# A change to a kernel

A Trainium2 kernel in raw Bass. Each change is traced through the code before it is run; then its result is given, and at the end why.

## The inputs

From the reference program:

~~~python
kernel_name = 'mk_adj_preln_d2_adj_128_8f1b4a'
~~~

The reference program's inputs, by name, type and shape:

~~~text
x: float32 [16, 1024, 128]
adj: float32 [1024, 1024]
L0_gnn_weight: float32 [128, 128]
L0_gnn_bias: float32 [128]
L1_gnn_w3_w: float32 [128, 256]
L1_gnn_w3_b: float32 [128]
L1_gnn_u3_w: float32 [128, 128]
L1_gnn_u3_b: float32 [128]
L1_gnn_w4_w: float32 [128, 256]
L1_gnn_w4_b: float32 [128]
L1_gnn_w5_w: float32 [128, 256]
L1_gnn_w5_b: float32 [128]
L1_gnn_u5_w: float32 [128, 128]
L1_gnn_u5_b: float32 [128]
~~~

## The kernel

This version passes the check below. Parts that the changes do not touch are left out, as marked.

~~~python
import concourse.bass as bass
from concourse import mybir
from contextlib import ExitStack
def gnn_kernel(nc, x, adj, w0, b0, w3, b3, u3, c3, w4, b4, w5, b5, u5, c5, out):
    F32 = mybir.dt.float32
    F32R = mybir.dt.float32r
    F16 = mybir.dt.float16
    I32 = mybir.dt.int32
    ACT = mybir.ActivationFunctionType
    ALU = mybir.AluOpType
    BATCHES, NODES, D = x.shape
    P = 128
    BLOCKS = NODES // P
    HALF = NODES // 2
    HB = BLOCKS // 2
    PAIRS = BATCHES // 2
    STEPS = 5
    ROUNDS = 2 + 2 * STEPS
    QS = 2 * STEPS
    END = STEPS - 1
    AHEAD = 2
    EPS = 1e-5
    SCALE16 = 4096.0
    TOP_EXP = 15
    M_SCALE = 2.0 ** -26
    M_EXP = TOP_EXP + 12 - 26 - TOP_EXP
    EXP_UNIT = float(1 << 23)
    LEAST_EXP = 37.0
    NEWTON_STEPS = 3
    MOMENT_OPS = 6 + 4 * NEWTON_STEPS
    RSQRT_GUESS = float(0x5F3759DF)
# ... lines 32 to 35 left out
    with ctx:
        def sb(name, shape, dt=F32):
            return ctx.enter_context(nc.sbuf_tensor(name, shape, dt))
        def two(name, shape, dt=F32):
            return [sb(f"{name}_{s}", shape, dt) for s in range(2)]
        def bank(name):
            return ctx.enter_context(nc.psum_tensor(name, [P, HALF], F32))
        def sem(name):
            return ctx.enter_context(nc.semaphore(name))
# ... lines 45 to 56 left out
        m_inv = sb("m_inv", [P, 1])
        l0_inv = sb("l0_inv", [P, 1])
        L0, WZ, WR, WV, UZR, UV = range(6)
        w_raw = sb("w_raw", [P, 6, D])
        w_hi = sb("w_hi", [P, 6, D], F16)
        w_lo = sb("w_lo", [P, 6, D], F16)
        w_max = sb("w_max", [P, 5])
        u5_max = sb("u5_max", [P, 1])
        w_exp = sb("w_exp", [P, 4], I32)
        w_scale = sb("w_scale", [P, 4])
        w_inv = sb("w_inv", [P, 4])
        BZ, BR, BV = range(3)
        bias_in = sb("bias_in", [P, 5])
        bias = sb("bias", [P, 3])
        b0_rows = sb("b0_rows", [P, D])
        x_in = two("x_in", [P, BLOCKS, D])
        x1 = two("x1", [P, BLOCKS, D])
# ... lines 74 to 81 left out
        h16_hi = two("h16_hi", [P, NODES], F16)
        h16_lo = two("h16_lo", [P, NODES], F16)
# ... lines 84 to 87 left out
        rstd = two("rstd", [P, BLOCKS])
        var_eps = two("var_eps", [P, BLOCKS])
        newton = two("newton", [P, BLOCKS])
        shift = two("shift", [P, BLOCKS])
        m_hi = sb("m_hi", [P, NODES], F16)
        m_lo = sb("m_lo", [P, NODES], F16)
        hu = sb("hu", [P, NODES])
        rh = sb("rh", [P, NODES])
# ... lines 96 to 100 left out
        ps_v = [bank("ps_v0"), bank("ps_v1")]
        ps_u = [bank("ps_u0"), bank("ps_u1")]
        ps_r = [bank("ps_r0"), bank("ps_r1")]
# ... lines 104 to 113 left out
        w_op = sem("w_op")
# ... lines 115 to 129 left out
        first_hi_in = [[sem(f"first_hi_in{s}{k}") for k in range(2)] for s in range(2)]
        first_lo_in = [[sem(f"first_lo_in{s}{k}") for k in range(2)] for s in range(2)]
# ... lines 132 to 135 left out
        z_done = sem("z_done")
# ... lines 137 to 141 left out
        hu_copied = sem("hu_copied")
        r_ready = sem("r_ready")
        z_ready = sem("z_ready")
        rh_hi_done = sem("rh_hi_done")
        cand_ready = sem("cand_ready")
# ... lines 147 to 149 left out
        nh_lo_done = sem("nh_lo_done")
        ny_lo_done = sem("ny_lo_done")
        r_sum = sem("r_sum")
        z_sum = sem("z_sum")
        rh_done = sem("rh_done")
        rh_lo_done = sem("rh_lo_done")
        diff_done = sem("diff_done")
# ... lines 157 to 160 left out
        out_ready = sem("out_ready")
        stats_done = [sem(f"stats_done{layer}") for layer in range(2)]
        y1_ready = sem("y1_ready")
        y0_ready = sem("y0_ready")
        h_first_done = sem("h_first_done")
        x_biased = sem("x_biased")
        y_layer0_ready = sem("y_layer0_ready")
        moment_asked = sem("moment_asked")
        moment_op = [sem(f"moment_op{layer}") for layer in range(2)]
        def cols(half):
            return slice(half * HALF, (half + 1) * HALF)
        def blks(half):
            return slice(half * HB, (half + 1) * HB)
        def flat(t, half):
            return t[:, blks(half), :].rearrange("p b d -> p (b d)")
        def all_rounds(eng, layer, step):
            def middle(p):
                step(p, 0, 0)
                step(p, 0, 1)
                with eng.Fori(0, STEPS - 2) as i:
                    step(p, 1 + i, 0)
                    step(p, 1 + i, 1)
            for slot in range(2):
                layer(0, slot)
            with eng.Fori(0, PAIRS - 1) as p:
                middle(p)
                for slot in range(2):
                    step(p, END, slot)
                    layer(p + 1, slot)
            middle(PAIRS - 1)
            for slot in range(2):
                step(PAIRS - 1, END, slot)
        def is_start(p):
            return type(p) is int and p == 0
        def is_final(p):
            return type(p) is int and p == PAIRS - 1
        def is_first(t):
            return type(t) is int and t == 0
        def is_end(t):
            return type(t) is int and t == END
        def layer_before(p, t, slot):
            if is_first(t) and slot == 0:
                return p, 1
            if is_end(t) and slot == 1 and not is_final(p):
                return p + 1, 0
            return None
        def n_step(p, t, slot):
            return QS * p + (2 * t + slot)
        def n_layer(p, slot):
            return 2 * p + slot
        def g_step(p, t, slot):
            late = 1 if is_end(t) and slot == 1 and not is_final(p) else 0
            return ROUNDS * p + (2 + late + 2 * t + slot)
        def g_layer(p, slot):
            return slot if is_start(p) else ROUNDS * (p - 1) + (2 + 2 * END + 1 + 2 * slot)
        def moments(e, p, layer, slot):
            n, op = n_layer(p, slot), moment_op[layer]
            c = MOMENT_OPS * n
            st, v, t, r, g = stats[slot], var_eps[slot], newton[slot], rstd[slot], gap[slot]
            def wait_apart(done):
                e.wait_ge(op, c + done)
                if e is nc.gpsimd:
                    e.sem_inc(moment_asked, 1)
            e.wait_ge(stats_done[layer], n + 1)
            e.tensor_tensor(mean[slot][:, :], st[:, :, 1], st[:, :, 4], op=ALU.add)
            e.tensor_tensor(g[:, :], st[:, :, 1], st[:, :, 4], op=ALU.subtract)
            e.tensor_tensor(v[:, :], st[:, :, 2], st[:, :, 5], op=ALU.add).then_inc(op, 1)
            e.wait_ge(op, c + 1)
            e.tensor_tensor(g[:, :], g[:, :], g[:, :], op=ALU.mult)
            e.tensor_scalar(mean[slot][:, :], mean[slot][:, :], -0.5, None, ALU.mult)
            e.tensor_scalar(v[:, :], v[:, :], 1.0 / D, EPS, ALU.mult, ALU.add).then_inc(op, 1)
            wait_apart(2)
            e.tensor_scalar(g[:, :], g[:, :], 0.25, None, ALU.mult).then_inc(op, 1)
            e.wait_ge(op, c + 3)
            e.tensor_tensor(v[:, :], v[:, :], g[:, :], op=ALU.add).then_inc(op, 1)
            wait_apart(4)
            e.tensor_scalar(r[:, :].bitcast(I32), v[:, :].bitcast(I32), -0.5, RSQRT_GUESS, ALU.mult, ALU.add)
            e.tensor_scalar(g[:, :], v[:, :], 0.5, None, ALU.mult).then_inc(op, 1)
            for k in range(NEWTON_STEPS):
                last_by = SCALE16 if k == NEWTON_STEPS - 1 else 1.0
                e.wait_ge(op, c + 4 * k + 5)
                e.tensor_tensor(t[:, :], r[:, :], r[:, :], op=ALU.mult).then_inc(op, 1)
                e.wait_ge(op, c + 4 * k + 6)
                if e is nc.vector:
                    e.scalar_tensor_tensor(out=t[:, :], in0=t[:, :], scalar=-last_by, in1=g[:, :],
                                           op0=ALU.mult, op1=ALU.mult).then_inc(op, 1)
                    e.wait_ge(op, c + 4 * k + 7)
                    e.scalar_tensor_tensor(out=r[:, :], in0=t[:, :], scalar=1.5 * last_by, in1=r[:, :],
                                           op0=ALU.add, op1=ALU.mult).then_inc(op, 2)
                    continue
                e.tensor_tensor(t[:, :], t[:, :], g[:, :], op=ALU.mult).then_inc(op, 1)
                wait_apart(4 * k + 7)
                e.tensor_scalar(t[:, :], t[:, :], -last_by, 1.5 * last_by, ALU.mult, ALU.add).then_inc(op, 1)
                e.wait_ge(op, c + 4 * k + 8)
                e.tensor_tensor(r[:, :], r[:, :], t[:, :], op=ALU.mult).then_inc(op, 1)
            e.wait_ge(op, c + MOMENT_OPS - 1)
            e.tensor_tensor(shift[slot][:, :], mean[slot][:, :], r[:, :], op=ALU.mult).then_inc(op, 1)
# ... lines 258 to 293 left out
            def layer(p, slot):
                if not is_start(p):
                    turn(p - 1, END, slot, n_step(p - 1, END, slot))
                if slot == 1:
                    turn_first(p, 0)
                    if not is_start(p):
                        store(p - 1, 1)
            def step(p, t, slot):
                if layer_before(p, t, slot) is None:
                    turn(p, t if slot == 1 else 0, 1 - slot, n_step(p, t, slot) - 1)
                if is_end(t) and slot == 1:
                    store(p, 0)
                if is_first(t) and not is_final(p):
                    sp.wait_ge(nh_lo_done, 2 * n_layer(p, slot) + 2)
                    load_x(p + 1, slot)
                if is_first(t) and slot == 0:
                    turn_first(p, 1)
# ... lines 311 to 315 left out
        def _(pool):
# ... lines 317 to 321 left out
            def layernorm0(p, slot):
                moments(nc.gpsimd, p, 0, slot)
                pool.wait_ge(moment_op[0], MOMENT_OPS * (n_layer(p, slot) + 1))
                pool.wait_ge(stored[slot], 16 * p if not is_start(p) else 16)
                pool.sem_inc(moment_asked, 1)
                for b in range(BLOCKS):
                    last = nc.gpsimd.tensor_scalar(y[slot][:, b, :], x_in[slot][:, b, :], rstd[slot][:, b:b + 1],
                                                   shift[slot][:, b:b + 1], ALU.mult, ALU.add)
                last.then_inc(y_layer0_ready, 1)
            def bias_x(p, slot):
                pool.wait_ge(y_layer0_ready, n_layer(p, slot) + 1)
                pool.sem_inc(moment_asked, 1)
                nc.gpsimd.tensor_tensor(x_in[slot][:, :, :], x_in[slot][:, :, :],
                                        b0_rows[:, :].unsqueeze(1).to_broadcast([P, BLOCKS, D]), op=ALU.add
                                        ).then_inc(x_biased, 1)
            def normalise1(p, slot):
                n = n_layer(p, slot)
                pool.wait_ge(moment_op[1], MOMENT_OPS * (n + 1))
                pool.sem_inc(moment_asked, 1)
                for b in range(HB):
                    last = nc.gpsimd.tensor_scalar(x_in[slot][:, b, :], x1[slot][:, b, :], rstd[slot][:, b:b + 1],
                                                   shift[slot][:, b:b + 1], ALU.mult, ALU.add)
                last.then_inc(y0_ready, 1)
            def layernorm1(p, slot):
                moments(nc.gpsimd, p, 1, slot)
                normalise1(p, slot)
                for b in range(HB, BLOCKS):
                    last = nc.gpsimd.tensor_scalar(x_in[slot][:, b, :], x1[slot][:, b, :], rstd[slot][:, b:b + 1],
                                                   shift[slot][:, b:b + 1], ALU.mult, ALU.add)
                last.then_inc(y1_ready, 1)
            def first_h(p, slot):
                for half in range(2):
                    pool.wait_ge(first_hi_in[slot][half], 16 * (p + 1))
                    pool.wait_ge(first_lo_in[slot][half], 16 * (p + 1))
                pool.sem_inc(moment_asked, 1)
                nc.gpsimd.tensor_tensor(h[slot][:, :], h16_hi[slot][:, :], h16_lo[slot][:, :], op=ALU.add
                                        ).then_inc(h_first_done, 1)
            def scale_weights():
                Z, R, V, U = range(4)
                pool.wait_ge(top_ready, 1)
                pool.wait_ge(w_maxed, 1)
                nc.gpsimd.tensor_scalar(u5_max[:, :], w_max[:, 4:5], 1.0 / SCALE16, None, ALU.mult)
                nc.gpsimd.tensor_scalar(w_max[:, V:V + 1], w_max[:, V:V + 1], m_inv[:, :], 1.0, ALU.mult, ALU.mult
                                        ).then_inc(w_op, 1)
                pool.wait_ge(w_op, 1)
                nc.gpsimd.tensor_scalar(w_max[:, V:V + 1], w_max[:, V:V + 1], u5_max[:, :], None, ALU.max
                                        ).then_inc(w_op, 1)
                pool.wait_ge(w_op, 2)
                nc.gpsimd.tensor_scalar(w_exp[:, :], w_max[:, 0:4].bitcast(I32), 1.0 / EXP_UNIT, LEAST_EXP,
                                        ALU.mult, ALU.max).then_inc(w_op, 1)
                pool.wait_ge(w_op, 3)
                nc.gpsimd.tensor_scalar(w_scale[:, :].bitcast(I32), w_exp[:, :], -EXP_UNIT,
                                        (254 + TOP_EXP) * EXP_UNIT, ALU.mult, ALU.add)
                nc.gpsimd.tensor_scalar(w_inv[:, :].bitcast(I32), w_exp[:, :], EXP_UNIT, -TOP_EXP * EXP_UNIT,
                                        ALU.mult, ALU.add).then_inc(w_op, 1)
                pool.wait_ge(w_op, 4)
                nc.gpsimd.tensor_scalar(w_inv[:, Z:R + 1], w_inv[:, Z:R + 1], m_inv[:, :], 1.0, ALU.mult, ALU.mult)
                nc.gpsimd.tensor_scalar(w_inv[:, U:U + 1], w_inv[:, U:U + 1], 1.0 / SCALE16, 1.0, ALU.mult, ALU.mult)
                for w, by, also in ((WZ, Z, 1.0), (WR, R, 1.0), (WV, V, m_inv[:, :]), (UZR, U, 1.0),
                                    (UV, V, 1.0 / SCALE16)):
                    last = nc.gpsimd.tensor_scalar(w_raw[:, w, :], w_raw[:, w, :], w_scale[:, by:by + 1], also,
                                                   ALU.mult, ALU.mult)
                last.then_inc(w_scaled, 1)
            layernorm0(0, 0)
            scale_weights()
            layernorm0(0, 1)
            pool.wait_ge(b0_in, 16)
            for slot in range(2):
                bias_x(0, slot)
            normalise1(0, 0)
            with pool.Fori(0, PAIRS - 1) as p:
                first_h(p, 0)
                normalise1(p, 1)
                first_h(p, 1)
                for slot in range(2):
                    layernorm0(p + 1, slot)
                    bias_x(p + 1, slot)
                layernorm1(p + 1, 0)
            first_h(PAIRS - 1, 0)
            normalise1(PAIRS - 1, 1)
            first_h(PAIRS - 1, 1)
        @block.tensor
        def _(pe):
            pe.wait_ge(ident_done, 2)
# ... lines 406 to 431 left out
            def big(half, blocks, slot, a_hi, a_lo, hi_ready, lo_ready):
                for k in blocks:
                    if half == 0 and k % HB == 0:
                        pe.wait_ge(*hi_ready[k // HB])
                        pe.wait_ge(*lo_ready[k // HB])
                    for n, (a, b) in enumerate(((a_hi, adj_hi), (a_hi, adj_lo), (a_lo, adj_hi))):
                        last = nc.tensor.matmul(ps_m[half][:, :], a[slot][:, k, :], b[:, k, cols(half)],
                                                start=(k == 0 and n == 0), stop=(k == BLOCKS - 1 and n == 2))
                if blocks[-1] == BLOCKS - 1:
                    last.then_inc(big_done, 1)
# ... lines 442 to 450 left out
                else:
                    big(half, blocks, slot, nh_hi, nh_lo, [(s, 16 * (STEPS * p + t)) for s in turned_hi[slot]],
                        [(s, 16 * (STEPS * p + t)) for s in turned_lo[slot]])
            def product(bank_out, w, a_hi, a_lo, half, start=True, stop=True):
                c = cols(half)
                nc.tensor.matmul(bank_out[:, :], w_hi[:, w, :], a_hi[:, c], start=start, stop=False)
                nc.tensor.matmul(bank_out[:, :], w_hi[:, w, :], a_lo[:, c], start=False, stop=False)
                return nc.tensor.matmul(bank_out[:, :], w_lo[:, w, :], a_hi[:, c], start=False, stop=stop)
            def transpose_h(slot, half, done):
                for k in range(HB):
                    c = (half * HB + k) * P
                    last = nc.tensor.transpose(ps_v[half][:, k * P:(k + 1) * P], h[slot][:, c:c + P], ident[:, :])
                last.then_inc(done, 1)
            def layer_out(p, slot):
                g, n = g_layer(p, slot), n_layer(p, slot)
# ... lines 466 to 477 left out
            def finish_candidate(q):
                for half in range(2):
                    pe.wait_ge(rh_hi_done, 2 * q + half + 1)
                    pe.wait_ge(rh_lo_done, 2 * q + half + 1)
                    product(ps_v[half], UV, rh_hi, rh_lo, half, start=False).then_inc(v_done, 1)
# ... lines 483 to 506 left out
            def step(p, t, slot):
# ... lines 508 to 519 left out
                if before is not None:
                    pe.wait_ge(x1_ready, 2 * n_layer(*before) + 2)
                else:
                    pe.wait_ge(z_sum, q)
                    pe.wait_ge(r_sum, 2 * q)
                if is_first(t):
                    pe.wait_ge(w_hi_done, 2)
                    pe.wait_ge(w_lo_done, 2)
                    for half in range(2):
                        pe.wait_ge(first_hi_in[slot][half], 16 * (p + 1))
                        pe.wait_ge(first_lo_in[slot][half], 16 * (p + 1))
                else:
                    pe.wait_ge(h16_lo_done, 2 * (q - 1))
                for half in range(2):
                    product(ps_u[half], UZR, h16_hi[slot], h16_lo[slot], half).then_inc(hu_done, 1)
                    if half == 1:
                        if before is None:
                            pe.wait_ge(cand_ready, 2 * q - 1)
                        product(ps_v[0], WV, m_hi, m_lo, 0, stop=False)
                    pe.wait_ge(m_hi_done, 2 * g + half + 1)
                    pe.wait_ge(m_lo_done, 2 * g + half + 1)
                    product(ps_r[half], WR, m_hi, m_lo, half).then_inc(r_done, 1)
                for half in range(2):
                    pe.wait_ge(hu_copied, 2 * q + half + 1)
                    product(ps_u[half], WZ, m_hi, m_lo, half).then_inc(z_done, 1)
                if before is None:
                    pe.wait_ge(cand_ready, 2 * q)
                product(ps_v[1], WV, m_hi, m_lo, 1, stop=False)
            all_rounds(pe, layer, step)
            finish_candidate(QS * PAIRS - 1)
            for half in range(2):
                pe.wait_ge(h_ready, 2 * QS * PAIRS - 1 + half)
                transpose_h(1, half, end_done)
        @block.scalar
        def _(act):
            act.dma_start(w_raw[:, L0, :], w0).then_inc(w0_in, 16)
            nc.scalar.preload_act_table(ACT.Sigmoid)
            act.wait_ge(adj_in_done[HB - 1], 16)
# ... lines 558 to 565 left out
            def round_adj(b):
                for half in range(2):
                    act.wait_ge(adjT_done, 2 * b + half + 1)
                    nc.scalar.activation(adj_hi[:, blks(half), b * P:(b + 1) * P],
                                         ps_adj[2 * (b % 3) + half][:, :].rearrange("p (k q) -> p k q", q=P),
                                         ACT.Identity, scale=top_scale[:, 0:1]).then_inc(adj_hi_done, 1)
            def round_weights():
                act.wait_ge(w0_in, 16)
                nc.scalar.activation(w_hi[:, L0, :], w_raw[:, L0, :], ACT.Identity, scale=top_scale[:, 1:2]
                                     ).then_inc(w_hi_done, 1)
            def round_turned_weights():
                act.wait_ge(wT_done, 1)
                nc.scalar.activation(w_hi[:, 1:5, :].rearrange("p k d -> p (k d)"), ps_r[0][:, :], ACT.Copy)
                nc.scalar.activation(w_hi[:, 5, :], ps_r[1][:, 0:D], ACT.Copy).then_inc(w_hi_done, 1)
            def round_y0(p, slot):
                act.wait_ge(y_layer0_ready, n_layer(p, slot) + 1)
                for half in range(2):
                    nc.scalar.activation(flat(ny_hi[slot], half), flat(y[slot], half), ACT.Relu
                                         ).then_inc(ny_hi_done, 1)
            def round_y1(p, slot):
                for half, ready in enumerate((y0_ready, y1_ready)):
                    act.wait_ge(ready, n_layer(p, slot) + 1)
                    nc.scalar.activation(flat(nh_hi[slot], half), flat(x_in[slot], half), ACT.Relu
                                         ).then_inc(nh_hi_done, 1)
            def round_h(q, slot):
                for half in range(2):
                    act.wait_ge(h_ready, 2 * q + half + 1)
                    nc.scalar.activation(h16_hi[slot][:, cols(half)], h[slot][:, cols(half)], ACT.Copy
                                         ).then_inc(h16_hi_done, 1)
            def round_m(g, half):
                act.wait_ge(big_done, 2 * g + half + 1)
                nc.scalar.activation(m_hi[:, cols(half)], ps_m[half][:, :], ACT.Copy, scale=M_SCALE
                                     ).then_inc(m_hi_done, 1)
            def copy_hu(q):
                for half in range(2):
                    act.wait_ge(hu_done, 2 * q + half + 1)
                    nc.scalar.activation(hu[:, cols(half)], ps_u[half][:, :], ACT.Identity,
                                         scale=w_inv[:, 3:4]).then_inc(hu_copied, 1)
            def candidate(q):
                for half in range(2):
                    act.wait_ge(v_done, 2 * q + half + 1)
                    nc.scalar.activation(cand[:, cols(half)], ps_v[half][:, :], ACT.Tanh,
                                         bias=bias[:, BV:BV + 1], scale=w_inv[:, 2:3]).then_inc(cand_ready, 1)
            act.wait_ge(top_ready, 1)
            for b in range(BLOCKS):
                round_adj(b)
                if b == HB - 1:
                    round_y0(0, 0)
            def layer(p, slot):
                g = g_layer(p, slot)
                if not is_start(p):
                    q = n_step(p - 1, END, slot)
                    candidate(q)
                    round_h(q, slot)
                    if slot == 0:
                        round_y0(p, 1)
                    else:
                        round_y1(p, 0)
                elif slot == 0:
                    round_weights()
                round_m(g, 0)
                round_m(g, 1)
                if is_start(p) and slot == 0:
                    round_y0(0, 1)
                    round_turned_weights()
                    act.wait_ge(bias_done, 1)
                elif is_start(p):
                    round_y1(0, 0)
            def step(p, t, slot):
                g, q, before = g_step(p, t, slot), n_step(p, t, slot), layer_before(p, t, slot)
                if before is None:
                    candidate(q - 1)
                    round_h(q - 1, 1 - slot)
                round_m(g, 0)
                round_m(g, 1)
                if before is None:
                    act.wait_ge(z_sum, q)
                copy_hu(q)
                if is_first(t) and slot == 0:
                    round_y1(p, 1)
                if is_end(t) and slot == 0 and not is_final(p):
                    round_y0(p + 1, 0)
                for half in range(2):
                    c = cols(half)
                    act.wait_ge(r_sum, 2 * q + half + 1)
                    nc.scalar.activation(rh[:, c], rh[:, c], ACT.Sigmoid, bias=bias[:, BR:BR + 1]
                                         ).then_inc(r_ready, 1)
                for half in range(2):
                    c = cols(half)
                    act.wait_ge(rh_done, 2 * q + half + 1)
                    nc.scalar.activation(rh_hi[:, c], rh[:, c], ACT.Copy).then_inc(rh_hi_done, 1)
                act.wait_ge(z_sum, q + 1)
                nc.scalar.activation(z[slot][:, :], z[slot][:, :], ACT.Sigmoid, bias=bias[:, BZ:BZ + 1]
                                     ).then_inc(z_ready, 1)
            all_rounds(act, layer, step)
            candidate(QS * PAIRS - 1)
        @block.vector
        def _(dve):
# ... lines 664 to 711 left out
            def sum_biases():
                dve.wait_ge(biases_in, 5 * 16)
                nc.vector.tensor_add(bias[:, BZ:BZ + 1], bias_in[:, 0:1], bias_in[:, 1:2])
                nc.vector.tensor_add(bias[:, BR:BR + 1], bias_in[:, 2:3], bias_in[:, 1:2])
                nc.vector.tensor_add(bias[:, BV:BV + 1], bias_in[:, 3:4], bias_in[:, 4:5]).then_inc(bias_done, 1)
            def rest_weights():
                dve.wait_ge(w_hi_done, 1)
                nc.vector.scalar_tensor_tensor(out=w_lo[:, L0, :], in0=w_raw[:, L0, :], scalar=top_scale[:, 1:2],
                                               in1=w_hi[:, L0, :], op0=ALU.mult, op1=ALU.subtract
                                               ).then_inc(w_lo_done, 1)
            def rest_turned_weights():
                dve.wait_ge(w_hi_done, 2)
                nc.vector.tensor_sub(w_lo[:, 1:5, :].rearrange("p k d -> p (k d)"), ps_r[0][:, :],
                                     w_hi[:, 1:5, :].rearrange("p k d -> p (k d)"))
                nc.vector.tensor_sub(w_lo[:, 5, :], ps_r[1][:, 0:D], w_hi[:, 5, :]).then_inc(w_lo_done, 1)
            def statistics(layer, slot, blocks=range(BLOCKS)):
                for b in blocks:
                    last = nc.vector.bn_stats(stats[slot][:, b, :], (x_in, x1)[layer][slot][:, b, :])
                if blocks[-1] == BLOCKS - 1:
                    last.then_inc(stats_done[layer], 1)
            def layer_sum(p, slot):
                n = n_layer(p, slot)
                for half in range(2):
                    dve.wait_ge(l0_done, 2 * n + half + 1)
                    dve.wait_ge(x_biased, n + 1)
                    nc.vector.scalar_tensor_tensor(out=flat(x1[slot], half), in0=ps_u[half][:, :],
                                                   scalar=l0_inv[:, :], in1=flat(x_in[slot], half),
                                                   op0=ALU.mult, op1=ALU.add).then_inc(x1_ready, 1)
                    dve.wait_ge(x1_ready, 2 * n + half + 1)
                    statistics(1, slot, range(half * HB, (half + 1) * HB))
            def layernorm1(p, slot):
                moments(nc.vector, p, 1, slot)
                dve.wait_ge(moment_op[1], MOMENT_OPS * (n_layer(p, slot) + 1))
                for b in range(HB, BLOCKS):
                    last = nc.vector.tensor_scalar(x_in[slot][:, b, :], x1[slot][:, b, :], rstd[slot][:, b:b + 1],
                                                   shift[slot][:, b:b + 1], ALU.mult, ALU.add)
                last.then_inc(y1_ready, 1)
            def rest_y0(p, slot):
                for half in range(2):
                    dve.wait_ge(ny_hi_done, 2 * n_layer(p, slot) + half + 1)
                    nc.vector.scalar_tensor_tensor(out=flat(ny_lo[slot], half), in0=flat(y[slot], half),
                                                   scalar=0.0, in1=flat(ny_hi[slot], half),
                                                   op0=ALU.max, op1=ALU.subtract).then_inc(ny_lo_done, 1)
            def rest_y1(p, slot):
                for half in range(2):
                    dve.wait_ge(nh_hi_done, 2 * n_layer(p, slot) + half + 1)
                    nc.vector.scalar_tensor_tensor(out=flat(nh_lo[slot], half), in0=flat(x_in[slot], half),
                                                   scalar=0.0, in1=flat(nh_hi[slot], half),
                                                   op0=ALU.max, op1=ALU.subtract).then_inc(nh_lo_done, 1)
            def rest_m(g, half):
                dve.wait_ge(m_hi_done, 2 * g + half + 1)
                nc.vector.scalar_tensor_tensor(out=m_lo[:, cols(half)], in0=ps_m[half][:, :], scalar=M_SCALE,
                                               in1=m_hi[:, cols(half)], op0=ALU.mult, op1=ALU.subtract
                                               ).then_inc(m_lo_done, 1)
            def new_state_begin(slot, q):
                for half in range(2):
                    c = cols(half)
                    dve.wait_ge(cand_ready, 2 * q + half + 1)
                    nc.vector.scalar_tensor_tensor(out=cand[:, c], in0=cand[:, c], scalar=SCALE16, in1=h[slot][:, c],
                                                   op0=ALU.mult, op1=ALU.subtract).then_inc(diff_done, 1)
            def new_state_end(slot, q):
                dve.wait_ge(z_ready, q + 1)
                for half in range(2):
                    c = cols(half)
                    dve.wait_ge(diff_done, 2 * q + half + 1)
                    nc.vector.tensor_mul(cand[:, c], cand[:, c], z[slot][:, c]).then_inc(zdiff_done, 1)
                for half in range(2):
                    c = cols(half)
                    dve.wait_ge(zdiff_done, 2 * q + half + 1)
                    nc.vector.tensor_add(h[slot][:, c], h[slot][:, c], cand[:, c]).then_inc(h_ready, 1)
            def rest_h16(slot, q):
                for half in range(2):
                    c = cols(half)
                    dve.wait_ge(h16_hi_done, 2 * q + half + 1)
                    nc.vector.tensor_sub(h16_lo[slot][:, c], h[slot][:, c], h16_hi[slot][:, c]
                                         ).then_inc(h16_lo_done, 1)
            def output(n, slot, pairs):
                for half in range(2):
                    dve.wait_ge(turned_lo[slot][half], 16 * STEPS * pairs)
                    nc.vector.scalar_tensor_tensor(out=flat(y[slot], half), in0=flat(n16_lo, half),
                                                   scalar=1.0 / SCALE16, in1=flat(x1[slot], half),
                                                   op0=ALU.mult, op1=ALU.add).then_inc(out_lo_ready, 1)
                for half in range(2):
                    dve.wait_ge(turned_hi[slot][half], 16 * STEPS * pairs)
                    dve.wait_ge(out_lo_ready, 2 * n + half + 1)
                    nc.vector.scalar_tensor_tensor(out=flat(y[slot], half), in0=flat(n16_hi, half),
                                                   scalar=1.0 / SCALE16, in1=flat(y[slot], half),
                                                   op0=ALU.mult, op1=ALU.add).then_inc(out_ready, 1)
# ... lines 800 to 804 left out
            for b in range(BLOCKS):
# ... lines 806 to 808 left out
                if b == BLOCKS - 3:
                    sum_weights()
                    dve.wait_ge(x_loaded[1], 16)
                    statistics(0, 1)
            def new_state(q, slot):
                new_state_begin(slot, q)
                new_state_end(slot, q)
                rest_h16(slot, q)
            def layer(p, slot):
                g = g_layer(p, slot)
                if not is_start(p):
                    new_state(n_step(p - 1, END, slot), slot)
                    if slot == 0:
                        rest_y0(p, 1)
                    else:
                        rest_y1(p, 0)
                elif slot == 0:
                    rest_weights()
                else:
                    layer_sum(0, 0)
                rest_m(g, 0)
                if is_start(p) and slot == 1:
                    layernorm1(0, 0)
                rest_m(g, 1)
                if is_start(p) and slot == 0:
                    rest_y0(0, 1)
                    sum_biases()
                    rest_turned_weights()
                elif is_start(p):
                    rest_y1(0, 0)
                elif slot == 1:
                    output(n_layer(p - 1, 1), 1, p)
            def step(p, t, slot):
                g, q, before = g_step(p, t, slot), n_step(p, t, slot), layer_before(p, t, slot)
                if before is None:
# ... lines 844 to 853 left out
                for half in range(2):
                    c = cols(half)
                    dve.wait_ge(hu_copied, 2 * q + half + 1)
                    dve.wait_ge(r_done, 2 * q + half + 1)
                    nc.vector.scalar_tensor_tensor(out=rh[:, c], in0=ps_r[half][:, :], scalar=w_inv[:, 1:2],
                                                   in1=hu[:, c], op0=ALU.mult, op1=ALU.add).then_inc(r_sum, 1)
                if is_first(t) and slot == 0:
                    rest_y1(p, 1)
                if is_end(t) and slot == 0 and not is_final(p):
                    rest_y0(p + 1, 0)
                if is_first(t):
                    dve.wait_ge(h_first_done, n_layer(p, slot) + 1)
                for half in range(2):
                    c = cols(half)
                    dve.wait_ge(r_ready, 2 * q + half + 1)
                    nc.vector.tensor_mul(rh[:, c], rh[:, c], h[slot][:, c]).then_inc(rh_done, 1)
                for half in range(2):
                    c = cols(half)
                    dve.wait_ge(rh_hi_done, 2 * q + half + 1)
                    nc.vector.tensor_sub(rh_lo[:, c], rh[:, c], rh_hi[:, c]).then_inc(rh_lo_done, 1)
                dve.wait_ge(z_done, 2 * (q + 1))
                for half in range(2):
                    c = cols(half)
                    last = nc.vector.scalar_tensor_tensor(out=z[slot][:, c], in0=ps_u[half][:, :],
                                                          scalar=w_inv[:, 0:1], in1=hu[:, c],
                                                          op0=ALU.mult, op1=ALU.add)
                last.then_inc(z_sum, 1)
                if is_end(t) and slot == 1 and is_final(p):
                    output(n_layer(p, 0), 0, p + 1)
                if is_first(t) and slot == 1 and not is_final(p):
# ... lines 884 to 894 left out
_INS = ["x", "adj", "L0_gnn_weight", "L0_gnn_bias", "L1_gnn_w3_w", "L1_gnn_w3_b", "L1_gnn_u3_w", "L1_gnn_u3_b",
        "L1_gnn_w4_w", "L1_gnn_w4_b", "L1_gnn_w5_w", "L1_gnn_w5_b", "L1_gnn_u5_w", "L1_gnn_u5_b"]
def kernel(**inputs):
# ... lines 898 to 903 left out
    for name in _INS:
        a = _np.ascontiguousarray(inputs[name])
        arrays[f"in_{name}_dram"] = a
        args.append(nc.dram_tensor(f"in_{name}_dram", a.shape, _mybir.dt.from_np(a.dtype), kind="ExternalInput").ap())
    shape = inputs["x"].shape
    args.append(nc.dram_tensor("out_0_dram", shape, _mybir.dt.float32, kind="ExternalOutput").ap())
# ... lines 910 to 913 left out
~~~

## The check

Each version is built for the chip and then run in the instruction-level simulator with its race detector on. The run must end, and the outputs must be finite and agree with the reference within bounds. A version can fail by a data race, a semaphore race, a deadlock, NaN or inf, wrong values, a read of memory that it has not written, or a refusal by the build. The simulator fills memory that was never written with NaN and refuses most reads of bytes that still belong to an earlier tile.

## Change 1, to the kernel above

~~~diff
--- before.py
+++ after.py
@@ -57,14 +57,14 @@
         m_inv = sb("m_inv", [P, 1])
         l0_inv = sb("l0_inv", [P, 1])
         L0, WZ, WR, WV, UZR, UV = range(6)
+        GATES, CAND = range(2)
         w_raw = sb("w_raw", [P, 6, D])
         w_hi = sb("w_hi", [P, 6, D], F16)
         w_lo = sb("w_lo", [P, 6, D], F16)
         w_max = sb("w_max", [P, 5])
-        u5_max = sb("u5_max", [P, 1])
-        w_exp = sb("w_exp", [P, 4], I32)
-        w_scale = sb("w_scale", [P, 4])
-        w_inv = sb("w_inv", [P, 4])
+        w_exp = sb("w_exp", [P, 2], I32)
+        w_scale = sb("w_scale", [P, 2])
+        w_inv = sb("w_inv", [P, 2])
         BZ, BR, BV = range(3)
         bias_in = sb("bias_in", [P, 5])
         bias = sb("bias", [P, 3])
@@ -150,7 +150,6 @@
         nh_lo_done = sem("nh_lo_done")
         ny_lo_done = sem("ny_lo_done")
         r_sum = sem("r_sum")
-        z_sum = sem("z_sum")
         rh_done = sem("rh_done")
         rh_lo_done = sem("rh_lo_done")
         diff_done = sem("diff_done")
@@ -161,7 +160,6 @@
         out_ready = sem("out_ready")
         stats_done = [sem(f"stats_done{layer}") for layer in range(2)]
         y1_ready = sem("y1_ready")
-        y0_ready = sem("y0_ready")
         h_first_done = sem("h_first_done")
         x_biased = sem("x_biased")
         y_layer0_ready = sem("y_layer0_ready")
@@ -338,47 +336,37 @@
                 n = n_layer(p, slot)
                 pool.wait_ge(moment_op[1], MOMENT_OPS * (n + 1))
                 pool.sem_inc(moment_asked, 1)
-                for b in range(HB):
+                for b in range(BLOCKS):
                     last = nc.gpsimd.tensor_scalar(x_in[slot][:, b, :], x1[slot][:, b, :], rstd[slot][:, b:b + 1],
                                                    shift[slot][:, b:b + 1], ALU.mult, ALU.add)
-                last.then_inc(y0_ready, 1)
+                    if b % HB == HB - 1:
+                        last.then_inc(y1_ready, 1)
             def layernorm1(p, slot):
                 moments(nc.gpsimd, p, 1, slot)
                 normalise1(p, slot)
-                for b in range(HB, BLOCKS):
-                    last = nc.gpsimd.tensor_scalar(x_in[slot][:, b, :], x1[slot][:, b, :], rstd[slot][:, b:b + 1],
-                                                   shift[slot][:, b:b + 1], ALU.mult, ALU.add)
-                last.then_inc(y1_ready, 1)
-            def first_h(p, slot):
-                for half in range(2):
-                    pool.wait_ge(first_hi_in[slot][half], 16 * (p + 1))
-                    pool.wait_ge(first_lo_in[slot][half], 16 * (p + 1))
-                pool.sem_inc(moment_asked, 1)
-                nc.gpsimd.tensor_tensor(h[slot][:, :], h16_hi[slot][:, :], h16_lo[slot][:, :], op=ALU.add
-                                        ).then_inc(h_first_done, 1)
             def scale_weights():
-                Z, R, V, U = range(4)
                 pool.wait_ge(top_ready, 1)
                 pool.wait_ge(w_maxed, 1)
-                nc.gpsimd.tensor_scalar(u5_max[:, :], w_max[:, 4:5], 1.0 / SCALE16, None, ALU.mult)
-                nc.gpsimd.tensor_scalar(w_max[:, V:V + 1], w_max[:, V:V + 1], m_inv[:, :], 1.0, ALU.mult, ALU.mult
+                nc.gpsimd.tensor_scalar(w_max[:, 3:5], w_max[:, 3:5], 1.0 / SCALE16, None, ALU.mult)
+                nc.gpsimd.tensor_scalar(w_max[:, 0:3], w_max[:, 0:3], m_inv[:, :], 1.0, ALU.mult, ALU.mult
                                         ).then_inc(w_op, 1)
                 pool.wait_ge(w_op, 1)
-                nc.gpsimd.tensor_scalar(w_max[:, V:V + 1], w_max[:, V:V + 1], u5_max[:, :], None, ALU.max
+                nc.gpsimd.tensor_scalar(w_max[:, 1:2], w_max[:, 1:2], w_max[:, 0:1], None, ALU.max)
+                nc.gpsimd.tensor_scalar(w_max[:, 2:3], w_max[:, 2:3], w_max[:, 4:5], None, ALU.max
                                         ).then_inc(w_op, 1)
                 pool.wait_ge(w_op, 2)
-                nc.gpsimd.tensor_scalar(w_exp[:, :], w_max[:, 0:4].bitcast(I32), 1.0 / EXP_UNIT, LEAST_EXP,
+                nc.gpsimd.tensor_scalar(w_max[:, 1:2], w_max[:, 1:2], w_max[:, 3:4], None, ALU.max).then_inc(w_op, 1)
+                pool.wait_ge(w_op, 3)
+                nc.gpsimd.tensor_scalar(w_exp[:, :], w_max[:, 1:3].bitcast(I32), 1.0 / EXP_UNIT, LEAST_EXP,
                                         ALU.mult, ALU.max).then_inc(w_op, 1)
-                pool.wait_ge(w_op, 3)
+                pool.wait_ge(w_op, 4)
                 nc.gpsimd.tensor_scalar(w_scale[:, :].bitcast(I32), w_exp[:, :], -EXP_UNIT,
                                         (254 + TOP_EXP) * EXP_UNIT, ALU.mult, ALU.add)
                 nc.gpsimd.tensor_scalar(w_inv[:, :].bitcast(I32), w_exp[:, :], EXP_UNIT, -TOP_EXP * EXP_UNIT,
                                         ALU.mult, ALU.add).then_inc(w_op, 1)
-                pool.wait_ge(w_op, 4)
-                nc.gpsimd.tensor_scalar(w_inv[:, Z:R + 1], w_inv[:, Z:R + 1], m_inv[:, :], 1.0, ALU.mult, ALU.mult)
-                nc.gpsimd.tensor_scalar(w_inv[:, U:U + 1], w_inv[:, U:U + 1], 1.0 / SCALE16, 1.0, ALU.mult, ALU.mult)
-                for w, by, also in ((WZ, Z, 1.0), (WR, R, 1.0), (WV, V, m_inv[:, :]), (UZR, U, 1.0),
-                                    (UV, V, 1.0 / SCALE16)):
+                pool.wait_ge(w_op, 5)
+                for w, by, also in ((WZ, GATES, m_inv[:, :]), (WR, GATES, m_inv[:, :]), (WV, CAND, m_inv[:, :]),
+                                    (UZR, GATES, 1.0 / SCALE16), (UV, CAND, 1.0 / SCALE16)):
                     last = nc.gpsimd.tensor_scalar(w_raw[:, w, :], w_raw[:, w, :], w_scale[:, by:by + 1], also,
                                                    ALU.mult, ALU.mult)
                 last.then_inc(w_scaled, 1)
@@ -390,16 +378,12 @@
                 bias_x(0, slot)
             normalise1(0, 0)
             with pool.Fori(0, PAIRS - 1) as p:
-                first_h(p, 0)
                 normalise1(p, 1)
-                first_h(p, 1)
                 for slot in range(2):
                     layernorm0(p + 1, slot)
                     bias_x(p + 1, slot)
                 layernorm1(p + 1, 0)
-            first_h(PAIRS - 1, 0)
             normalise1(PAIRS - 1, 1)
-            first_h(PAIRS - 1, 1)
         @block.tensor
         def _(pe):
             pe.wait_ge(ident_done, 2)
@@ -451,11 +435,14 @@
                 else:
                     big(half, blocks, slot, nh_hi, nh_lo, [(s, 16 * (STEPS * p + t)) for s in turned_hi[slot]],
                         [(s, 16 * (STEPS * p + t)) for s in turned_lo[slot]])
-            def product(bank_out, w, a_hi, a_lo, half, start=True, stop=True):
+            def product(bank_out, w, a_hi, a_lo, half, start=True, stop=True, reopen=False):
                 c = cols(half)
-                nc.tensor.matmul(bank_out[:, :], w_hi[:, w, :], a_hi[:, c], start=start, stop=False)
-                nc.tensor.matmul(bank_out[:, :], w_hi[:, w, :], a_lo[:, c], start=False, stop=False)
-                return nc.tensor.matmul(bank_out[:, :], w_lo[:, w, :], a_hi[:, c], start=False, stop=stop)
+                nc.tensor.matmul(bank_out[:, :], w_hi[:, w, :], a_hi[:, c], start=start, stop=False,
+                                 skip_group_check=reopen)
+                nc.tensor.matmul(bank_out[:, :], w_hi[:, w, :], a_lo[:, c], start=False, stop=False,
+                                 skip_group_check=reopen)
+                return nc.tensor.matmul(bank_out[:, :], w_lo[:, w, :], a_hi[:, c], start=False, stop=stop,
+                                        skip_group_check=reopen)
             def transpose_h(slot, half, done):
                 for k in range(HB):
                     c = (half * HB + k) * P
@@ -520,7 +507,7 @@
                 if before is not None:
                     pe.wait_ge(x1_ready, 2 * n_layer(*before) + 2)
                 else:
-                    pe.wait_ge(z_sum, q)
+                    pe.wait_ge(z_ready, q)
                     pe.wait_ge(r_sum, 2 * q)
                 if is_first(t):
                     pe.wait_ge(w_hi_done, 2)
@@ -541,10 +528,11 @@
                     product(ps_r[half], WR, m_hi, m_lo, half).then_inc(r_done, 1)
                 for half in range(2):
                     pe.wait_ge(hu_copied, 2 * q + half + 1)
-                    product(ps_u[half], WZ, m_hi, m_lo, half).then_inc(z_done, 1)
-                if before is None:
-                    pe.wait_ge(cand_ready, 2 * q)
-                product(ps_v[1], WV, m_hi, m_lo, 1, stop=False)
+                    product(ps_u[half], WZ, m_hi, m_lo, half, start=False, reopen=True).then_inc(z_done, 1)
+                    if half == 0:
+                        if before is None:
+                            pe.wait_ge(cand_ready, 2 * q)
+                        product(ps_v[1], WV, m_hi, m_lo, 1, stop=False)
             all_rounds(pe, layer, step)
             finish_candidate(QS * PAIRS - 1)
             for half in range(2):
@@ -583,8 +571,8 @@
                     nc.scalar.activation(flat(ny_hi[slot], half), flat(y[slot], half), ACT.Relu
                                          ).then_inc(ny_hi_done, 1)
             def round_y1(p, slot):
-                for half, ready in enumerate((y0_ready, y1_ready)):
-                    act.wait_ge(ready, n_layer(p, slot) + 1)
+                for half in range(2):
+                    act.wait_ge(y1_ready, 2 * n_layer(p, slot) + half + 1)
                     nc.scalar.activation(flat(nh_hi[slot], half), flat(x_in[slot], half), ACT.Relu
                                          ).then_inc(nh_hi_done, 1)
             def round_h(q, slot):
@@ -599,13 +587,12 @@
             def copy_hu(q):
                 for half in range(2):
                     act.wait_ge(hu_done, 2 * q + half + 1)
-                    nc.scalar.activation(hu[:, cols(half)], ps_u[half][:, :], ACT.Identity,
-                                         scale=w_inv[:, 3:4]).then_inc(hu_copied, 1)
+                    nc.scalar.activation(hu[:, cols(half)], ps_u[half][:, :], ACT.Copy).then_inc(hu_copied, 1)
             def candidate(q):
                 for half in range(2):
                     act.wait_ge(v_done, 2 * q + half + 1)
                     nc.scalar.activation(cand[:, cols(half)], ps_v[half][:, :], ACT.Tanh,
-                                         bias=bias[:, BV:BV + 1], scale=w_inv[:, 2:3]).then_inc(cand_ready, 1)
+                                         bias=bias[:, BV:BV + 1], scale=w_inv[:, CAND:CAND + 1]).then_inc(cand_ready, 1)
             act.wait_ge(top_ready, 1)
             for b in range(BLOCKS):
                 round_adj(b)
@@ -616,14 +603,16 @@
                 if not is_start(p):
                     q = n_step(p - 1, END, slot)
                     candidate(q)
+                    round_m(g, 0)
                     round_h(q, slot)
                     if slot == 0:
                         round_y0(p, 1)
                     else:
                         round_y1(p, 0)
-                elif slot == 0:
-                    round_weights()
-                round_m(g, 0)
+                else:
+                    if slot == 0:
+                        round_weights()
+                    round_m(g, 0)
                 round_m(g, 1)
                 if is_start(p) and slot == 0:
                     round_y0(0, 1)
@@ -639,7 +628,7 @@
                 round_m(g, 0)
                 round_m(g, 1)
                 if before is None:
-                    act.wait_ge(z_sum, q)
+                    act.wait_ge(r_sum, 2 * q)
                 copy_hu(q)
                 if is_first(t) and slot == 0:
                     round_y1(p, 1)
@@ -648,15 +637,18 @@
                 for half in range(2):
                     c = cols(half)
                     act.wait_ge(r_sum, 2 * q + half + 1)
-                    nc.scalar.activation(rh[:, c], rh[:, c], ACT.Sigmoid, bias=bias[:, BR:BR + 1]
-                                         ).then_inc(r_ready, 1)
+                    nc.scalar.activation(rh[:, c], rh[:, c], ACT.Sigmoid, bias=bias[:, BR:BR + 1],
+                                         scale=w_inv[:, GATES:GATES + 1]).then_inc(r_ready, 1)
                 for half in range(2):
                     c = cols(half)
                     act.wait_ge(rh_done, 2 * q + half + 1)
                     nc.scalar.activation(rh_hi[:, c], rh[:, c], ACT.Copy).then_inc(rh_hi_done, 1)
-                act.wait_ge(z_sum, q + 1)
-                nc.scalar.activation(z[slot][:, :], z[slot][:, :], ACT.Sigmoid, bias=bias[:, BZ:BZ + 1]
-                                     ).then_inc(z_ready, 1)
+                for half in range(2):
+                    c = cols(half)
+                    act.wait_ge(z_done, 2 * q + half + 1)
+                    last = nc.scalar.activation(z[slot][:, c], ps_u[half][:, :], ACT.Sigmoid,
+                                                bias=bias[:, BZ:BZ + 1], scale=w_inv[:, GATES:GATES + 1])
+                last.then_inc(z_ready, 1)
             all_rounds(act, layer, step)
             candidate(QS * PAIRS - 1)
         @block.vector
@@ -741,11 +733,13 @@
                     statistics(1, slot, range(half * HB, (half + 1) * HB))
             def layernorm1(p, slot):
                 moments(nc.vector, p, 1, slot)
-                dve.wait_ge(moment_op[1], MOMENT_OPS * (n_layer(p, slot) + 1))
-                for b in range(HB, BLOCKS):
-                    last = nc.vector.tensor_scalar(x_in[slot][:, b, :], x1[slot][:, b, :], rstd[slot][:, b:b + 1],
-                                                   shift[slot][:, b:b + 1], ALU.mult, ALU.add)
-                last.then_inc(y1_ready, 1)
+            def first_h(p, slot):
+                for half in range(2):
+                    c = cols(half)
+                    dve.wait_ge(first_hi_in[slot][half], 16 * (p + 1))
+                    dve.wait_ge(first_lo_in[slot][half], 16 * (p + 1))
+                    nc.vector.tensor_add(h[slot][:, c], h16_hi[slot][:, c], h16_lo[slot][:, c]
+                                         ).then_inc(h_first_done, 1)
             def rest_y0(p, slot):
                 for half in range(2):
                     dve.wait_ge(ny_hi_done, 2 * n_layer(p, slot) + half + 1)
@@ -817,27 +811,31 @@
             def layer(p, slot):
                 g = g_layer(p, slot)
                 if not is_start(p):
-                    new_state(n_step(p - 1, END, slot), slot)
+                    q = n_step(p - 1, END, slot)
+                    new_state_begin(slot, q)
+                    rest_m(g, 0)
+                    new_state_end(slot, q)
+                    rest_h16(slot, q)
                     if slot == 0:
                         rest_y0(p, 1)
                     else:
                         rest_y1(p, 0)
+                    rest_m(g, 1)
+                    if slot == 1:
+                        output(n_layer(p - 1, 1), 1, p)
                 elif slot == 0:
                     rest_weights()
-                else:
-                    layer_sum(0, 0)
-                rest_m(g, 0)
-                if is_start(p) and slot == 1:
-                    layernorm1(0, 0)
-                rest_m(g, 1)
-                if is_start(p) and slot == 0:
+                    rest_m(g, 0)
+                    rest_m(g, 1)
                     rest_y0(0, 1)
                     sum_biases()
                     rest_turned_weights()
-                elif is_start(p):
+                else:
+                    layer_sum(0, 0)
+                    rest_m(g, 0)
+                    layernorm1(0, 0)
+                    rest_m(g, 1)
                     rest_y1(0, 0)
-                elif slot == 1:
-                    output(n_layer(p - 1, 1), 1, p)
             def step(p, t, slot):
                 g, q, before = g_step(p, t, slot), n_step(p, t, slot), layer_before(p, t, slot)
                 if before is None:
@@ -855,14 +853,14 @@
                     c = cols(half)
                     dve.wait_ge(hu_copied, 2 * q + half + 1)
                     dve.wait_ge(r_done, 2 * q + half + 1)
-                    nc.vector.scalar_tensor_tensor(out=rh[:, c], in0=ps_r[half][:, :], scalar=w_inv[:, 1:2],
-                                                   in1=hu[:, c], op0=ALU.mult, op1=ALU.add).then_inc(r_sum, 1)
+                    nc.vector.tensor_add(rh[:, c], ps_r[half][:, :], hu[:, c]).then_inc(r_sum, 1)
                 if is_first(t) and slot == 0:
                     rest_y1(p, 1)
                 if is_end(t) and slot == 0 and not is_final(p):
                     rest_y0(p + 1, 0)
                 if is_first(t):
-                    dve.wait_ge(h_first_done, n_layer(p, slot) + 1)
+                    first_h(p, slot)
+                    dve.wait_ge(h_first_done, 2 * n_layer(p, slot) + 2)
                 for half in range(2):
                     c = cols(half)
                     dve.wait_ge(r_ready, 2 * q + half + 1)
@@ -871,13 +869,6 @@
                     c = cols(half)
                     dve.wait_ge(rh_hi_done, 2 * q + half + 1)
                     nc.vector.tensor_sub(rh_lo[:, c], rh[:, c], rh_hi[:, c]).then_inc(rh_lo_done, 1)
-                dve.wait_ge(z_done, 2 * (q + 1))
-                for half in range(2):
-                    c = cols(half)
-                    last = nc.vector.scalar_tensor_tensor(out=z[slot][:, c], in0=ps_u[half][:, :],
-                                                          scalar=w_inv[:, 0:1], in1=hu[:, c],
-                                                          op0=ALU.mult, op1=ALU.add)
-                last.then_inc(z_sum, 1)
                 if is_end(t) and slot == 1 and is_final(p):
                     output(n_layer(p, 0), 0, p + 1)
                 if is_first(t) and slot == 1 and not is_final(p):
~~~

### Trace

1. Hunks in order:
- Allocation: `u5_max` goes; `w_exp`, `w_scale`, `w_inv` shrink to [P, 2]; `GATES, CAND` added.
- Semaphores `z_sum` and `y0_ready` go.
- Pool: `normalise1` covers all blocks with two `y1_ready` increments; Pool `first_h` goes; `scale_weights` is rebuilt over `w_max` and `w_op`.
- PE: `product` gains `reopen`; WZ accumulates in `ps_u`; the `ps_v[1]` product moves; `z_sum` wait becomes `z_ready`.
- ACT: `round_y1` counts, unscaled `copy_hu`, `round_m(g, 0)` before `round_h` in `layer`, scaled sigmoids, z taken from `ps_u`.
- DVE: `layernorm1` keeps only moments; `first_h` arrives; `layer` reordered; `r_sum` is a plain add; the z block goes.

2. Weight scaling. The old operations put Z, R, V, U in columns 0 to 3 and u5 in column 4. New: columns 3:5 times 1/4096, columns 0:3 times `m_inv`, increment to 1. After that wait, column 1 = max(1, 0) and column 2 = max(2, 4), to 2. Column 1 = max(1, 3), to 3. `w_exp` reads 1:3, to 4. `w_scale` and `w_inv`, to 5; the wait is 5. Does any read cross an unfinished write? Column 3 is written one instruction before the one that raises 1. All operations stay in their own partitions, so no Q7 core reads what another one wrote. Every dependent read is also behind a later increment. Two columns match `GATES` = 0, `CAND` = 1.

3. Algebra. WZ and WR become w·s·m_inv, UZR becomes u·s/4096, and `w_inv` is 1/s. The `ps_u` sum of the UZR and WZ products is s times the gate argument; `hu + ps_r` is the same for r. The sigmoids apply `scale=w_inv[:, GATES:GATES + 1]` before the bias. The candidate already used this shared form. Could a shared exponent ruin fp16 hi/lo precision? It takes the largest of both families, so there is no overflow; the smaller family loses bits only if the families lie many binades apart. `M_EXP` is -14 and the candidate already pairs an `m_inv` family with a 1/4096 family. The margin seems ample, though `m_inv`'s producing lines (`top_factors`) are left out.

4. PSUM reopening. For `ps_u[half]`: UZR `start=True` clears and sets the bits over the 512 columns; ACT copies; PE waits `hu_copied >= 2q + half + 1`; WZ issues three matmuls with `start=False`. By the Trainium skill's account of PSUM, bits remain set until the next `first_mm` in that bank and quadrant, so WZ adds. Is there an intervening `start=True` in that bank? Between them come the other half's `ps_u` product, `ps_v[0]`, `ps_r` and, for half 1, `ps_v[1]`: other banks. The accumulation is intact, and ACT's read is ordered against both PE writes.

5. `ps_u` release. ACT reads z halves after `z_done` 2q+1 and 2q+2, then raises `z_ready` to q+1. At the next ordinary step PE waits `z_ready >= q`. At q = 1 that is the sigmoid of q = 0. With a layer in between, PE waits only `x1_ready`, and `layer_out` is partly left out. Can the layer's product overwrite `ps_u` early? A product over layer m needs `m_hi_done` for its g; ACT raises that in `round_m(g, 0)`, after its z sigmoids in a strict FIFO queue. The new reader is thus ahead of the write so far as the visible lines show.

6. `ps_v[1]` product, now between z halves, waits `cand_ready >= 2q`. ACT runs `candidate(q - 1)` before `copy_hu(q)`, and PE has already passed `hu_copied` 2q+1. That wait is met on arrival. The final PE reader of `m_hi` half 1 is merely a different product on the same queue.

7. `hu`, `z`, `rh` reuse. ACT overwrites `hu` at q after `r_sum >= 2q`; the only reader left is the r add. Where a layer precedes, ACT itself passed `r_sum` 2q for the previous sigmoid. ACT writes `z[slot]` at q; the last reader is DVE's multiply at q-2. ACT has passed `r_sum` of q, raised by DVE after it waited `zdiff_done` for that multiply. DVE reads new z only after `z_ready >= q + 1`, raised by the second half. `rh` keeps its old handshakes: ACT's rounding read is behind `rh_hi_done`, which DVE waits.

8. `first_h` on DVE. At p = 0: slot 0 raises `h_first_done` to 2, wait 2; slot 1 to 4, wait 4. At p = 1, slot 0: n = 2, wait 6, count 6. Can its DMA waits block the loads they need? `r_sum` earlier in that step needs `hu_copied`, which needs PE's UZR product, which already waited the same four DMA semaphores. The next ACT overwrite of `h16_hi` waits `h_ready`, raised later by DVE. The next `h16_lo` writer is DVE. ACT's previous read of `h` was acknowledged through `h16_hi_done`. No path runs backward.

9. `y1_ready`. Pool's order is n = 0, 1, 2, ...; each gives two increments, and `round_y1` waits 2n+1, 2n+2. n = 0 gives 1, 2; n = 1 gives 3, 4; the last (PAIRS-1, 1) fits as well. Pool writes `x_in` blocks HB.. that DVE used to write: does that race `layer_sum`'s read? Pool waits `moment_op[1] >= 18(n+1)`, whose chain begins after `stats_done`, after DVE's wait on `x1_ready`. `x1` is re-written only after the next `x_biased`, later on Pool.

10. DVE's last `moment_op` wait is gone. Might Pool's next moments overlap the final `shift` write? Pool waits 18(n+1) in `normalise1` first. In the other direction DVE starts (p, 1) after `rest_y1(p, 0)`, which depends on Pool's normalise of (p, 0); the increments remain ordered. The exact DVE call site is left out.

11. Pool runs further ahead without `first_h`. `layernorm0(p + 1, ...)` still waits `stats_done[0]` and, before it writes `y`, `stored[slot]` at 16(p+1). The statistics come from left-out DVE lines. Removed `moment_asked` increments have no printed waiter.

12. Reordered layer. ACT: candidate, `round_m(g, 0)`, `round_h`. DVE: begin, `rest_m(g, 0)`, end, `rest_h16`. `rest_m` needs `m_hi_done`, which ACT gives before it needs `h_ready`. Consistent, not a cycle. It does need PE to raise `big_done` 2g+1 without the new h. For slot 0 the y0 rounding was done at step END slot 0; for slot 1 in layer slot 0, before. PE's `layer` lines are left out; a layer multiplies `ny`, not `h`.

13. Weighing: the riskiest new access is the accumulation and z read of `ps_u`, closed by the `hu_copied`, `z_done` and `z_ready` waits. The remaining doubt is PE's unseen layer order and shared-exponent precision. No visible line fails, so a pass is forecast.

Verdict before the run: it passes the check (chance of passing: 83 in 100).

### Result

The version passed the check. It also gave the right result on a Trainium2 chip.

## Why change 1 passed

A near version failed with a data race:

~~~text
RaceCondition: Single-core race (core 0)
READ(h_0) without proper synchronization with prior op WRITE(h_0) which is DVE instruction #135, but this READ is only synchronized with DVE instructions through #131.
Prior Instruction I-3748 : DVE TensorTensor wait:S[first_lo_in00]>=R[DVE_tmp_3744] out=[dt.float32@h_0_set:[[1024, 128], [1, 512]]] in=[dt.float16@h16_hi_0_set:[[1024, 128], [1, 512]], dt.float16@h16_lo_0_set:[[1024, 128], [1, 512]]] op=AluOpType.add 
[cut]
~~~

From that version to this one:

~~~diff
--- before.py
+++ after.py
@@ -161,4 +161,5 @@
         stats_done = [sem(f"stats_done{layer}") for layer in range(2)]
         y1_ready = sem("y1_ready")
+        h_first_done = sem("h_first_done")
         x_biased = sem("x_biased")
         y_layer0_ready = sem("y_layer0_ready")
@@ -738,5 +739,6 @@
                     dve.wait_ge(first_hi_in[slot][half], 16 * (p + 1))
                     dve.wait_ge(first_lo_in[slot][half], 16 * (p + 1))
-                    nc.vector.tensor_add(h[slot][:, c], h16_hi[slot][:, c], h16_lo[slot][:, c])
+                    nc.vector.tensor_add(h[slot][:, c], h16_hi[slot][:, c], h16_lo[slot][:, c]
+                                         ).then_inc(h_first_done, 1)
             def rest_y0(p, slot):
                 for half in range(2):
@@ -859,4 +861,5 @@
                 if is_first(t):
                     first_h(p, slot)
+                    dve.wait_ge(h_first_done, 2 * n_layer(p, slot) + 2)
                 for half in range(2):
                     c = cols(half)
~~~

The easiest place to break was the move of `first_h` from Pool to DVE. DVE now writes `h[slot]` and reads it shortly after in `tensor_mul(rh[:, c], rh[:, c], h[slot][:, c])`. The Trainium skill's page on VectorE states that the drain between two DVE instructions does not make a same-engine read-after-write safe; it names a semaphore among the things that remove the stale read, and says that AWS's compiler treats such a pair as needing one.

`r_ready` does not supply it. ACT's sigmoid follows `r_sum`, which DVE raised before `first_h`, so that wait covers only earlier DVE work.

The line that holds is `dve.wait_ge(h_first_done, 2 * n_layer(p, slot) + 2)`, fed by one increment per half. For n = 0 the count and wait are both 2; for n = 1 both are 4.

The near version lacks the semaphore, the `.then_inc(h_first_done, 1)` and the wait. Its message names a WRITE of `h_0` as DVE instruction #135, while the READ is synchronised only through #131. I-3748 waits on `first_lo_in00` and adds `h16_hi_0` and `h16_lo_0` over 512 columns, so it is `first_h` for slot 0, half 0. The reader is cut off; it is likely the `rh` multiply, whose visible ordering reaches DVE only through `r_sum`. The rule comes from the skill page, and the message shows the checker enforcing it.

The trace in hindsight. The forecast was right. Step 8 decided it only in part: it recounted `h_first_done` correctly (2, 4, and 6 at n = 2) and closed the DMA waits. It did not say that DVE reads its own fresh write, nor that this wait orders it, and step 13 named `ps_u` as the riskiest access instead. 

The result settles for this run the doubt in step 3 about the shared exponent's precision and in step 12 about the layer order. Steps 3, 5, 10 and 12 leaned on left-out lines; "a layer multiplies `ny`, not `h`" was partly a guess. The `ps_u` accumulation argued in steps 4 and 5 also held, both in the simulator and in the separate chip run.

To carry over. When a producer moves onto the engine that also reads its result, check for a completion semaphore between the write and the read, and check that existing waits were not raised from work issued before the new write.
